# A change to a kernel

A Trainium2 kernel in raw Bass. Each change is traced through the code before it is run; then its result is given, and at the end why.

## The inputs

From the reference program:

~~~python
kernel_name = 'mk_lm_tower_d1_tok_ids768_r4_75bcf1'
~~~

The reference program's inputs, by name, type and shape:

~~~text
x: int32 [16, 128]
mask_BS_i1_0: int32 [16, 128]
L0_tok_token_emb: float32 [8000, 192]
L0_tok_pos_emb: float32 [128, 192]
L0_tok_type_emb: float32 [2, 192]
L0_tok_gamma: float32 [192]
L0_tok_beta: float32 [192]
L0_attn_W_qkv: float32 [192, 4608]
L0_attn_b_qkv: float32 [4608]
L0_attn_W_proj: float32 [1536, 192]
L0_attn_b_proj: float32 [192]
L0_ffn_ln1_g: float32 [192]
L0_ffn_ln1_b: float32 [192]
L0_ffn_in_w: float32 [576, 192]
L0_ffn_in_b: float32 [576]
L0_ffn_out_w: float32 [192, 192]
L0_ffn_out_b: float32 [192]
L0_ffn_mlp_w1: float32 [192, 768]
L0_ffn_mlp_b1: float32 [768]
L0_ffn_mlp_w2: float32 [768, 192]
L0_ffn_mlp_b2: float32 [192]
L0_ffn_ln2_g: float32 [192]
L0_ffn_ln2_b: float32 [192]
L0_ffn_gate_w: float32 [4, 192]
L0_ffn_gate_b: float32 [4]
L0_ffn_exp_w1: float32 [4, 192, 768]
L0_ffn_exp_b1: float32 [4, 768]
L0_ffn_exp_w2: float32 [4, 768, 192]
L0_ffn_exp_b2: float32 [4, 192]
~~~

## The kernel

This version passes the check below. Parts that the changes do not touch are left out, as marked.

~~~python
import numpy as np
from contextlib import ExitStack
import concourse.bass as bass
from concourse import mybir
from concourse.alu_op_type import AluOpType as ALU
F32 = mybir.dt.float32
F32R = mybir.dt.float32r
I32 = mybir.dt.int32
ACT = mybir.ActivationFunctionType
X = mybir.AxisListType.X
P = 128
BATCH, SEQ = 16, 128
TOKENS = BATCH * SEQ
TILES = TOKENS // P
D = 192
MAIN, TAIL = P, D - P
CHUNKS = 8
QKV = CHUNKS * D
GROUP = P // CHUNKS
GROUPS = P // GROUP
QUAD = 4
# ... lines 22 to 24 left out
NEXP = 4
FFNS = 1 + NEXP
class Signal:
    def __init__(self, sem, per_turn, before=0, lent=0, step=1):
        self.sem, self.per_turn, self.before, self.lent, self.step = sem, per_turn, before + lent, lent, step
    def lend(self, engine):
        engine.sem_inc(self.sem, self.lent * self.step)
    def at(self, turn, event):
        if isinstance(turn, int) and isinstance(event, int):
            value = (self.before + turn * self.per_turn + event + 1) * self.step
            assert value > 0
            return value
        return turn * (self.per_turn * self.step) + (self.before + event + 1) * self.step
class Steps:
    def __init__(self, engine, signal, turn, first=0, passed=None):
        self.engine, self.mark, self.turn, self.count, self.passed = engine, signal, turn, first, passed
    def then(self, instruction, settle=True):
# ... lines 42 to 45 left out
    def settle(self):
        self.engine.wait_ge(self.mark.sem, self.mark.at(self.turn, self.count - 1))
# ... lines 48 to 52 left out
    found, (slot, hi), filled = [], first, {}
# ... lines 54 to 83 left out
        last = nc.vector.bn_stats(stats[:, i, :], tile)
# ... lines 85 to 87 left out
        last = nc.vector.bn_aggr(moments[:, i, :], stats[:, i, :])
# ... lines 89 to 93 left out
    moments, rstd, both = norm["moments"], norm["rstd"][:, tiles], norm["both"][:, tiles]
# ... lines 95 to 104 left out
def mixer_input(nc, steps, norm, hin, part, unit):
# ... lines 106 to 113 left out
    else:
        steps.then(nc.vector.tensor_tensor(zn[:, :, 0:D], zn[:, :, 0:D], wide(norm["shift"]), ALU.add))
        nc.vector.tensor_copy(zn[:, :, D:D + TAIL], zn[:, :, MAIN:D]).then_inc(norm["zn_ready"], 1)
def attention(nc, keep, dram):
    UNIT = 2
    UNITS = TILES // UNIT
    UT = UNIT * P
    UG = UNIT * GROUPS
    QUADS = UG // QUAD
    RING = 4
    VCUT = 512
    VCUTS = QKV // VCUT
    PAIRS = CHUNKS // 2
    KTILES = CHUNKS + PAIRS
    EMBED_PARTS = 3 + ROOT_PARTS + 2
    with ExitStack() as ctx:
        sb = lambda name, shape, dt=F32: ctx.enter_context(nc.sbuf_tensor(f"attn_{name}", shape, dt))
        ps = lambda name, shape: ctx.enter_context(nc.psum_tensor(name, shape, F32))
        sem = lambda name: ctx.enter_context(nc.semaphore(f"attn_{name}"))
        w_q, w_k, w_v = keep["w_qkv"]
        w_out_main, w_out_pairs = keep["w_proj"]
        b_qk = sb("b_qk", [P, 2 * QKV // P])
        b_v = sb("b_v", [P, QKV])
# ... lines 137 to 145 left out
        xn = sb("xn", [P, UNIT, MAIN + 2 * TAIL])
        xt_hi, xt_lo, xt_twin_hi, xt_twin_lo = (sb(n, [P, UT], F32R) for n in ("xt_hi", "xt_lo", "xt_twin_hi", "xt_twin_lo"))
        q_main, k_main = (sb(n, [P, UG, P]) for n in ("q_main", "k_main"))
        q_tail, k_tail = (sb(n, [TAIL, UG, P]) for n in ("q_tail", "k_tail"))
        probs = sb("probs", [P, QUADS, QUAD, P])
        pt = sb("pt", [P, 2, QUAD, P])
        v_flat = sb("v_flat", [P, QKV])
        v_rows = sb("v_rows", [P, UNIT, GROUPS, D])
        mixed_rows = sb("mixed_rows", [P, KTILES, P])
        v_raw = v_rows[:, :, :, :].rearrange("p b g d -> p (b g d)")
        stage = [(sb(f"stage_main{i}", [P, QKV])[:, :], sb(f"stage_tail{i}", [TAIL, QKV])[:, :]) for i in range(2)]
        stage.append((v_raw[:, 0:QKV], v_raw[0:TAIL, QKV:2 * QKV]))
        neg_max = sb("neg_max", [P, QUADS, QUAD])
        sums = sb("sums", [P, QUADS, QUAD])
        inverse = sb("inverse", [P, QUADS, QUAD])
        stats = sb("stats", [P, UNIT, 6])
        moments = sb("moments", [P, UNIT, 2])
# ... lines 163 to 170 stand in the diff
        HIS_OF = {"X": 2}
        WAY_IN = " ".join(f"A{i}" for i in range(EMBED_PARTS)) + " N0 N1 N2 N3 N4 N5 X0 W0 V0 V1 V2 Q0 Q1 " + " ".join(f"A{EMBED_PARTS + i} Q{2 + 2 * i} Q{3 + 2 * i}" for i in range(EMBED_PARTS)) + " Q20 Q21 Q22 Q23"
        TURN = """S0 +N0 +N1 S1 +N2 I0 V3 +N3 +N4 V4 +N5 I1 S2 V5 +X0 S3 T0 +Q0 I2 I3 +Q1 T1 +Q2 M0 R0 -Z0 +Q3 +Q4 +Q5 M1 R1
                  -Z1 -Z2 +Q6 +B0 +Q7 T2 +Q8 +B1 +Q9 O0 +Q10 O1 T3 -Z3 -Z4 +Q11 +B2 O2 M2 R2 -Z5 -Z6 -Z7 +V0 O3 +Q12 F0 -Z8 -Z9 +Q13 M3 R3
                  -Z10 -Z11 -Z12 -Z13 -Z14 +V1 +Q14 +B3 +Q15 +V2 +Q16 +B4 O4 +Q17 +B5 +Q18 O5 +Q19 +B6 +Q20 +Q21 +B7 +Q22 +Q23 +B8 O6 O7 -Z15 F1"""
        plan = lambda steps, more=True, first=(0, 0): plan_of(steps, SLOTS_OF, HIS_OF, {"M": "T", "V": "X", "Q": "X"}, more, first)
        SLOTS_BEFORE = 2 + QK_SLOTS + VCUTS
        HIS_BEFORE = 2
        _, SLOTS, HIS = plan(TURN)
        assert SLOTS % RING == 0
        bank = lambda slot: (slot + SLOTS_BEFORE) % RING
        def qk_place(i):
            is_k, s = i < QK_SLOTS // 2, i % (QK_SLOTS // 2)
            bias = b_qk[:, s + is_k * QK_SLOTS // 2:s + is_k * QK_SLOTS // 2 + 1]
            return is_k, s if s < CHUNKS else None, 2 * (s - CHUNKS), bias
        def emptied_by(kind, i):
            if kind == "Q":
                return ("act",) if qk_place(i)[1] is not None else ("act", "dve")
            return ("act",) if kind == "T" else ("dve",)
        def emptied_events(steps):
            count, events = {"act": 0, "dve": 0}, {}
            for kind, i, slot, *_ in steps:
# ... lines 193 to 200 left out
        LAST_EVENTS, _ = emptied_events(plan(TURN, False)[0])
        WAY_EVENTS = {slot: {e: n - EMPTIED_BEFORE[e] for e, n in found.items()} for slot, found in WAY_EVENTS.items()}
        for slot in range(-RING, 0):
            assert WAY_EVENTS[slot] == {e: n - EMPTIED[e] for e, n in TURN_EVENTS[SLOTS + slot].items()}
        emptied = {"act": Signal(sem("act_emptied"), EMPTIED["act"], EMPTIED_BEFORE["act"]),
                   "dve": Signal(sem("dve_emptied"), EMPTIED["dve"], EMPTIED_BEFORE["dve"])}
        ring_filled = Signal(sem("ring_filled"), SLOTS, SLOTS_BEFORE)
        ring_hi = Signal(sem("ring_hi"), HIS, HIS_BEFORE)
        xn_ready = Signal(sem("xn_ready"), 1, 1)
        scored = Signal(sem("scored"), QUADS)
        max_ready = Signal(sem("max_ready"), QUADS)
        exps_ready = Signal(sem("exps_ready"), QUADS, lent=2)
        inverse_ready = Signal(sem("inverse_ready"), QUADS)
        probs_ready = Signal(sem("probs_ready"), QUADS)
        mixed = Signal(sem("mixed"), QUADS, lent=QUADS)
        mains_taken = Signal(sem("mains_taken"), QUADS, lent=1)
        tails_taken = Signal(sem("tails_taken"), QUADS, lent=1)
        out_filled = Signal(sem("out_filled"), UNIT, lent=1)
        out_read = Signal(sem("out_read"), UNIT, lent=UNIT)
        v_sent = Signal(sem("v_sent"), UNIT, 1, lent=1, step=16)
        v_rows_loaded = Signal(sem("v_rows_loaded"), UNIT, 1, step=16 * CHUNKS)
        residual_biased = Signal(sem("residual_biased"), 1)
        h1_stored = sem("h1_stored")
        ids_loaded, rows_loaded, pos_loaded = sem("ids_loaded"), sem("rows_loaded"), sem("pos_loaded")
        token_rows = [sem(f"token_rows{u}") for u in range(UNITS)]
        weights_loaded, weights_hi, weights_lo = ([sem(f"weights_{n}{i}") for i in range(3)] for n in ("loaded", "hi", "lo"))
        ident_ready, low_ready = sem("ident_ready"), sem("low_ready")
        pool_main = [sem(f"pool_main{i}") for i in range(3)]
        setup_step = Signal(sem("setup_step"), 0)
        emb_step = Signal(sem("emb_step"), 0)
# ... lines 231 to 233 left out
        dve_step = Signal(sem("dve_step"), NORM_STEPS, NORM_STEPS)
        block = ctx.enter_context(nc.Block())
        rows = lambda turn: slice(turn * UT, (turn + 1) * UT)
        tiles = lambda unit: slice(unit * UNIT, (unit + 1) * UNIT)
        W_Q, W_K, W_V = range(3)
        def main_lo_of(engine, i):
            main_hi, main_lo, _ = keep["w_qkv"][i]
            return engine.tensor_tensor(main_lo, stage[i][0], raw(main_hi), ALU.subtract)
        def tail_lo_of(engine, i):
            stack = keep["w_qkv"][i][2]
            return engine.tensor_tensor(stack[TAIL:P, :], stage[i][1], raw(stack[0:TAIL, :]), ALU.subtract)
        last_v = lambda i, more: [slot for kind, n, slot, _, _ in plan(TURN, more)[0] if (kind, n) == ("V", i)][0]
        class Place:
            last = False
        def wait_emptied(engine, turn, slot):
# ... lines 249 to 251 left out
            for name, event in events[slot].items():
                engine.wait_ge(emptied[name].sem, emptied[name].at(turn, event))
        def turns(do):
            Place.last = False
            walk(0, way_in, do)
            for turn in range(UNITS - 1):
                walk(turn, plan(TURN)[0], do)
            Place.last = True
            walk(UNITS - 1, plan(TURN, False)[0], do)
        @block.sync
        def _(sp):
            def move_v(turn, event, slot):
# ... lines 264 to 267 left out
                sp.wait_ge(mixed.sem, mixed.at(turn, {-1: -3, 0: -1, 1: 1}[event]))
                sp.dma_start(there, v_flat[:, :]).then_inc(v_sent.sem, 16)
                sp.wait_ge(v_sent.sem, v_sent.at(turn, event))
                apart(sp, keep["passed"])
                back = there.rearrange("(g t) (c d) -> c t g d", t=GROUP, c=CHUNKS)
                for c in range(CHUNKS):
                    sp.dma_start(v_rows[c * GROUP:(c + 1) * GROUP, b, :, :], back[c]).then_inc(v_rows_loaded.sem, 16)
            def store(turn):
                sp.wait_ge(out_read.sem, out_read.at(turn, UNIT - 1))
                sp.dma_start(dram["h1"][rows(turn), :].rearrange("(b p) d -> p b d", p=P), h[:, tiles(turn), :]).then_inc(h1_stored, 16)
            def load_weights(i):
                main, tail = stage[i]
                cut = dram["w_qkv"][:, i * QKV:(i + 1) * QKV]
                sp.dma_start(main, cut[0:MAIN, :]).then_inc(weights_loaded[i], 16)
                sp.dma_start(tail, cut[MAIN:D, :]).then_inc(weights_loaded[i], 16)
# ... lines 283 to 299 left out
        def _(pool):
            def gather(unit):
                for t in range(unit * UNIT, (unit + 1) * UNIT):
                    nc.gpsimd.indirect_dma_start(h[:, t, :], None, dram["token_emb"],
                                                 bass.IndirectOffsetOnAxis(ap=ids[:, 0, t:t + 1], axis=0)).then_inc(token_rows[unit], 16)
# ... lines 305 to 318 left out
            weight_lows(W_K)
# ... lines 320 to 323 left out
            for part, (to, of) in enumerate(((slice(0, P), slice(0, MAIN)), (slice(0, TAIL), slice(MAIN, D)), (slice(TAIL, P), slice(MAIN, D)))):
# ... lines 325 to 330 left out
            nc.gpsimd.tensor_tensor(mix_stack[:, :], mix_raw[:, 1, :], raw(mix_half[:, :]), ALU.subtract)
            def normalise(turn, n, slot, hi, source):
                pool.wait_ge(inverse_ready.sem, inverse_ready.at(turn, n))
                apart(pool, keep["passed"])
                for j in range(QUAD):
                    last = nc.gpsimd.tensor_scalar(probs[:, n, j, :], probs[:, n, j, :], inverse[:, n, j:j + 1],
                                                   float(D) ** -0.5, ALU.mult, ALU.mult)
# ... lines 338 to 344 stand in the diff
                wait_emptied(pe, turn, slot - RING)
            def transposes(turn, _, slot, hi, source):
                pe.wait_ge(xn_ready.sem, xn_ready.at(turn, event_of(slot)))
                if slot < 0:
                    pe.wait_ge(ident_ready, 2)
                for part in range(2):
# ... lines 351 to 354 left out
            def project_qk(turn, i, slot, hi, source):
                is_k, s = i < QK_SLOTS // 2, i % (QK_SLOTS // 2)
                w_hi, w_lo, w_stack = w_k if is_k else w_q
                cols = slice(s * P, (s + 1) * P)
                if i == 0:
                    wait_emptied(pe, turn, source)
                if slot < 0 and s == 0:
                    pe.wait_ge(weights_lo[W_K if is_k else W_Q], 1)
                slot_free(turn, slot)
                passes = ((w_hi, xt_hi), (w_hi, xt_lo), (w_lo, xt_hi), (w_stack, xt_twin_hi), (w_stack, xt_twin_lo))
                for k, (w, x) in enumerate(passes):
                    last = nc.tensor.matmul(ring[:, bank(slot), 0:UT], w[:, cols], x[:, :], start=k == 0, stop=k == 4)
                last.then_inc(ring_filled.sem, 1)
            def project_v(turn, i, slot, hi, source):
                w_hi, w_lo, w_stack = w_v
                b, s = divmod(i, VCUTS)
                tile, cols = slice(b * P, (b + 1) * P), slice(s * VCUT, (s + 1) * VCUT)
                if i == 0:
                    wait_emptied(pe, turn, source)
# ... lines 374 to 377 left out
                for k, (x, w) in enumerate(passes):
                    last = nc.tensor.matmul(ring[:, bank(slot), :], x[:, tile], w[:, cols], start=k == 0, stop=k == 4)
                last.then_inc(ring_filled.sem, 1)
            def scores(turn, n, slot, hi, source):
                if n == 0:
                    wait_emptied(pe, turn, -1)
                if n < UNIT:
                    pe.wait_ge(out_read.sem, out_read.at(turn, n - UNIT))
                pe.wait_ge(exps_ready.sem, exps_ready.at(turn, n - 2))
                groups = range(n * QUAD, (n + 1) * QUAD)
                for j, g in enumerate(groups):
                    nc.tensor.matmul(ps_scores[:, n % 2, j, :], q_main[:, g, :], k_main[:, g, :], start=j == 0, stop=False)
                for j, g in enumerate(groups):
                    last = nc.tensor.matmul(ps_scores[:, n % 2, j, :], q_tail[:, g, :], k_tail[:, g, :], start=False, stop=j == QUAD - 1)
                last.then_inc(scored.sem, 1)
            def turn_probs(turn, n, slot, hi, source):
                pe.wait_ge(probs_ready.sem, probs_ready.at(turn, n))
                slot_free(turn, slot)
                for j in range(QUAD):
                    last = nc.tensor.transpose(ring[:, bank(slot), j * P:(j + 1) * P], probs[:, n, j, :], keep["ident"][:, :])
                last.then_inc(ring_filled.sem, 1)
            def mix(turn, n, slot, hi, source):
                b = n // (QUADS // UNIT)
                pe.wait_ge(v_rows_loaded.sem, v_rows_loaded.at(turn, b - 1))
                wait_emptied(pe, turn, source)
                pe.wait_ge(mains_taken.sem, mains_taken.at(turn, n - 1))
                apart(pe, keep["passed"])
# ... lines 405 to 416 stand in the diff
                if part == 0:
                    pe.wait_ge(mains_taken.sem, mains_taken.at(turn, (b + 1) * (QUADS // UNIT) - 1))
                    pe.wait_ge(tails_taken.sem, tails_taken.at(turn, (b + 1) * (QUADS // UNIT) - 1))
                    if b == 0:
                        pe.wait_ge(keep["w_proj_loaded"], 32)
                    pe.wait_ge(exps_ready.sem, exps_ready.at(turn, QUADS - UNIT + b))
                for c in range(part * KTILES // OUTS, (part + 1) * KTILES // OUTS):
                    w = w_out_main[:, c] if c < CHUNKS else w_out_pairs[:, c - CHUNKS]
                    last = nc.tensor.matmul(out_of(b), mixed_rows[:, c, :], w, start=c == 0, stop=c == KTILES - 1)
                if part == OUTS - 1:
                    last.then_inc(out_filled.sem, 1)
            turns({"S": scores, "V": project_v, "X": transposes, "T": turn_probs, "Q": project_qk, "M": mix, "O": project_out})
        def spread(tensor, c):
            return tensor[:, :, c * GROUP:(c + 1) * GROUP]
# ... lines 431 to 441 stand in the diff
                signal.lend(act)
            def weight_his(i):
                main_hi, _, stack = keep["w_qkv"][i]
                main, tail = stage[i]
                act.wait_ge(weights_loaded[i], 32)
                nc.scalar.activation(main_hi, main, ACT.Copy)
                nc.scalar.activation(stack[0:TAIL, :], tail, ACT.Copy).then_inc(weights_hi[i], 1)
            def split_x(turn, _, slot, hi, source):
                for part, to in enumerate((xt_hi, xt_twin_hi)):
                    act.wait_ge(ring_filled.sem, ring_filled.at(turn, slot + part))
                    nc.scalar.activation(to[:, :], ring[:, bank(slot + part), 0:UT], ACT.Copy).then_inc(ring_hi.sem, 1)
            def take_qk(turn, i, slot, hi, source):
# ... lines 454 to 456 left out
                act.wait_ge(ring_filled.sem, ring_filled.at(turn, slot))
                if main is not None:
                    last = nc.scalar.activation(spread(k_main if is_k else q_main, main), from_ring(slot), ACT.Identity, bias=bias)
                else:
                    last = nc.scalar.activation(spread(k_tail if is_k else q_tail, pair), from_ring(slot, 0), ACT.Identity, bias=bias[0:TAIL, :])
                last.then_inc(emptied["act"].sem, 1)
            def exps(turn, n, slot, hi, source):
                act.wait_ge(max_ready.sem, max_ready.at(turn, n))
                for j in range(QUAD):
                    last = nc.scalar.activation(probs[:, n, j, :], ps_scores[:, n % 2, j, :], ACT.Exp,
                                                bias=neg_max[:, n, j:j + 1], accum_out=sums[:, n, j:j + 1])
                last.then_inc(exps_ready.sem, 1)
            def turned_probs(turn, n, slot, hi, source):
                act.wait_ge(ring_filled.sem, ring_filled.at(turn, slot))
                act.wait_ge(mixed.sem, mixed.at(turn, n - 2))
                nc.scalar.activation(pt[:, n % 2, :, :], ring[:, bank(slot), :].rearrange("p (j k) -> p j k", j=QUAD), ACT.Copy).then_inc(emptied["act"].sem, 1)
            def take_mains(turn, n, slot, hi, source):
                b = n // (QUADS // UNIT)
# ... lines 475 to 481 stand in the diff
            act.dma_start(beta[:, :], dram["beta"].to_broadcast([P, D])).then_inc(rows_loaded, 16)
            act.dma_start(b_qk[:, :], dram["b_qk"]).then_inc(biases_loaded, 16)
            act.dma_start(b_v[:, :], dram["b_v"].to_broadcast([P, QKV])).then_inc(biases_loaded, 16)
            act.dma_start(b_proj[:, :], dram["b_proj"].to_broadcast([P, D])).then_inc(biases_loaded, 16)
            for row, name in (("gain", "ln1_g"), ("shift", "ln1_b")):
                act.dma_start(keep["norm"][row][:, :], dram[name].to_broadcast([P, D])).then_inc(keep["ln1_loaded"], 16)
            weight_his(W_V)
            weight_his(W_Q)
            turns({"S": exps, "X": split_x, "T": turned_probs, "Q": take_qk, "R": take_mains, "W": lambda *_: weight_his(W_K)})
        @block.vector
        def _(dve):
            steps = Steps(dve, setup_step, 0)
            steps.then(nc.vector.memset(keep["low_rows"][0:TAIL, :], 0.0))
            steps.then(nc.vector.memset(keep["low_rows"][TAIL:P, :], 1.0))
            dve.sem_inc(low_ready, 1)
            dve.wait_ge(ids_loaded, 16)
            steps.then(nc.vector.tensor_copy(type_id[:, :], ids[:, 1, :]))
            dve.wait_ge(pos_loaded, 32)
# ... lines 500 to 525 left out
            def embed_first(turn, i, slot, hi, source):
                embed(*divmod(i, EMBED_PARTS))
            def embed_next(turn, part, slot, hi, source):
                if turn + 2 < UNITS:
                    embed(turn + 2, part)
            def query_lows(turn, i, slot, hi, source):
# ... lines 532 to 534 left out
            def norm(turn, part, slot, hi, source):
# ... lines 536 to 549 left out
            def split_x(turn, _, slot, hi, source):
                for part, (to, of) in enumerate(((xt_lo, xt_hi), (xt_twin_lo, xt_twin_hi))):
                    dve.wait_ge(ring_hi.sem, ring_hi.at(turn, hi + part))
                    nc.vector.tensor_tensor(to[:, :], ring[:, bank(slot + part), 0:UT], raw(of[:, :]), ALU.subtract).then_inc(emptied["dve"].sem, 1)
            def take_qk(turn, i, slot, hi, source):
# ... lines 555 to 557 left out
                dve.wait_ge(ring_filled.sem, ring_filled.at(turn, slot))
                nc.vector.tensor_scalar(spread(k_tail if is_k else q_tail, pair + 1), from_ring(slot, 1), bias[TAIL:P, :], None,
                                        ALU.add).then_inc(emptied["dve"].sem, 1)
            def biased_v(turn, i, slot, hi, source):
                b, s = divmod(i, VCUTS)
                if s == 0:
                    event = (-1 if slot < 0 else 1) if b == 0 else 0
                    dve.wait_ge(v_sent.sem, v_sent.at(turn, event - 1))
                    if event == -1:
                        dve.wait_ge(biases_loaded, 48)
                cols = slice(s * VCUT, (s + 1) * VCUT)
                dve.wait_ge(ring_filled.sem, ring_filled.at(turn, slot))
                nc.vector.tensor_tensor(v_flat[:, cols], ring[:, bank(slot), :], b_v[:, cols], ALU.add).then_inc(emptied["dve"].sem, 1)
            def row_max(turn, n, slot, hi, source):
                dve.wait_ge(scored.sem, scored.at(turn, n))
                nc.vector.tensor_reduce(out=neg_max[:, n, :], in_=ps_scores[:, n % 2, :, :], op=ALU.max, axis=X, negate=True).then_inc(max_ready.sem, 1)
            def invert(turn, n, slot, hi, source):
                dve.wait_ge(exps_ready.sem, exps_ready.at(turn, n))
                nc.vector.reciprocal(inverse[:, n, :], sums[:, n, :]).then_inc(inverse_ready.sem, 1)
            def take_tails(turn, n, slot, hi, source):
                b = n // (QUADS // UNIT)
# ... lines 579 to 585 stand in the diff
                if part < 3:
                    if part == 0:
                        dve.wait_ge(out_read.sem, out_read.at(turn, -1))
                    mine = range(part * MIX_UNIT, (part + 1) * MIX_UNIT)
                    moments_of(nc, mix_steps, norm["stats"], norm["moments"][:, mine.start:mine.stop, :], [h[:, t, :] for t in mine])
                elif part < 3 + TWICE_PARTS:
                    twice_normed(nc, mix_steps, norm, part - 3, slice(0, 3 * MIX_UNIT))
                else:
                    if part == 3 + TWICE_PARTS:
                        dve.wait_ge(keep["ln1_loaded"], 32)
                    mixer_input(nc, mix_steps, norm, keep["hin"], part - 3 - TWICE_PARTS, 0)
            def finish(turn, b, slot, hi, source):
                t = turn * UNIT + b
                if b == 0:
                    nc.vector.tensor_tensor(h[:, tiles(turn), :], h[:, tiles(turn), :], wide(b_proj), ALU.add).then_inc(residual_biased.sem, 1)
                dve.wait_ge(residual_biased.sem, residual_biased.at(turn, 0))
                dve.wait_ge(out_filled.sem, out_filled.at(turn, b))
                nc.vector.tensor_tensor(h[:, t, :], out_of(b), h[:, t, :], ALU.add).then_inc(out_read.sem, 1)
            turns({"A": embed_first, "B": embed_next, "W": query_lows, "N": norm, "S": row_max, "I": invert, "V": biased_v, "X": split_x, "Q": take_qk, "R": take_tails, "F": finish, "Z": mixer_norm})
def mixer(nc, keep, dram):
    UNIT = MIX_UNIT
    UNITS = TILES // UNIT
    UT = UNIT * P
    RING = 4
    STRIPS = P // 32
    SETS = HEADS // STRIPS
    WIDE = SETS * P
    PAIR = 2 * HD
    with ExitStack() as ctx:
        sb = lambda name, shape, dt=F32: ctx.enter_context(nc.sbuf_tensor(f"mix_{name}", shape, dt))
        ps = lambda name, shape: ctx.enter_context(nc.psum_tensor(f"mix_{name}", shape, F32))
        sem = lambda name: ctx.enter_context(nc.semaphore(f"mix_{name}"))
# ... lines 618 to 621 left out
        even, odd = sb("even", [P, 1]), sb("odd", [P, 1])
        lane = sb("lane", [P, 1], I32)
        hin = keep["hin"]
        norm = keep["norm"]
        zn = norm["zn"]
# ... lines 627 to 632 left out
        pt = sb("pt", [P, STRIPS, SETS, P])
# ... lines 634 to 675 left out
        bank = lambda step, i, part=0: slot_of[step, i, part] % RING
# ... lines 677 to 680 left out
        scored, max_ready, exps_ready = sem("scored"), sem("max_ready"), sem("exps_ready")
        turned, spread, mixed, out_filled = sem("turned"), sem("spread"), sem("mixed"), sem("out_filled")
# ... lines 683 to 686 left out
        dve_setup = Signal(sem("dve_setup"), 0)
        dve_norm = Signal(sem("dve_norm"), 0)
# ... lines 689 to 691 left out
        for (step, i, part), slot in slot_of.items():
# ... lines 693 to 713 left out
        def _(pool):
# ... lines 715 to 717 left out
            for f in range(FFNS):
                w1_hi, _, _, w2 = keep["ffn"][f]
                if f:
                    pool.wait_ge(weights_lo, 3 * f)
                for half_rows in range(2):
                    pool.dma_start(stage[half_rows * TAIL:(half_rows + 1) * TAIL, 1, :], dram["w1"][f, MAIN:D, :]).then_inc(stage_loaded, 16)
                pool.dma_start(stage[:, 0, :], dram["w1"][f, 0:MAIN, :]).then_inc(stage_loaded, 16)
# ... lines 725 to 730 left out
        def _(pe):
            def slot_free(step, i, part=0):
                slot = slot_of[step, i, part]
                if slot >= RING:
                    for signal, count in emptied[slot - RING]:
                        pe.wait_ge(signal, count)
            def transposes(unit):
                pe.wait_ge(norm["zn_ready"], unit + 1)
# ... lines 739 to 741 left out
                        last = nc.tensor.transpose(ring[:, bank("X", unit, part), b * P:(b + 1) * P], zn[:, b, part * P:(part + 1) * P], keep["ident"][:, :])
                    last.then_inc(x_filled, 1)
            def project_qk(i):
# ... lines 745 to 748 left out
                cols = slice(s * P, (s + 1) * P)
                passes = ((w_hi, zt_hi, 0), (w_hi, zt_lo, 0), (w_lo, zt_hi, 0), (w_stack, zt_hi, 1), (w_stack, zt_lo, 1))
                for k, (w, z, part) in enumerate(passes):
                    last = nc.tensor.matmul(ring[:, bank("Q", i), :], w[:, cols], z[:, part, :], start=k == 0, stop=k == 4)
# ... lines 753 to 759 left out
                    last = nc.tensor.matmul(ring[:, bank("V", i), 0:D], z[:, part, tile], w[:, 3 * P:3 * P + D], start=k == 0, stop=k == 4)
                last.then_inc(v_filled, 1)
            def scores(t):
# ... lines 763 to 768 left out
                if t:
                    pe.wait_ge(exps_ready, 2 * t)
# ... lines 771 to 777 left out
            def turn_probs(t):
                for i in range(STRIPS):
                    if i % 2 == 0:
                        pe.wait_ge(exps_ready, 2 * t + i // 2 + 1)
                    slot_free("T", t, i)
                    for s in range(SETS):
                        last = nc.tensor.transpose(ring[:, bank("T", t, i), s * P:(s + 1) * P], probs[:, i, s, :], keep["ident"][:, :])
# ... lines 785 to 791 left out
                        last = nc.tensor.matmul(ring[32 * i:32 * i + 32, bank("I", t), s * P:(s + 1) * P], wide, keep["ident"][:, :], start=True, stop=True)
                last.then_inc(spread, 1)
            def mix(t):
# ... lines 795 to 803 left out
                        last = nc.tensor.matmul(ring[rows, bank("A", t), s * P:(s + 1) * P], v_pad[:, unit % 2, b, i * SETS + s, :], pt[:, i, s, :], start=True, stop=True)
                last.then_inc(mixed, 1)
            def project_out(t):
# ... lines 807 to 812 left out
                last.then_inc(out_filled, 1)
            walk_order({"X": transposes, "Q": project_qk, "V": project_v, "S": scores, "T": turn_probs, "I": spread_inverse, "A": mix, "O": project_out})
        @block.scalar
        def _(act):
# ... lines 817 to 820 left out
            def split_z(unit):
                for part in range(2):
                    act.wait_ge(x_filled, 2 * unit + part + 1)
                    nc.scalar.activation(zt_hi[:, part, :], ring[:, bank("X", unit, part), :], ACT.Copy).then_inc(zt_hi_ready, 1)
            def take_qk(i):
# ... lines 826 to 837 left out
                nc.scalar.activation(k_tail[TAIL:P, unit % 2, :, :], by_tile, ACT.Identity, scale=odd[TAIL:P, 0:1], bias=b_odd[TAIL:P, 2:3]).then_inc(tail_ready, 1)
            def exps(t):
                for i in range(STRIPS):
# ... lines 841 to 843 left out
                    if i % 2:
                        last.then_inc(exps_ready, 1)
            def take_inverse(t):
                act.wait_ge(spread, t + 1)
                nc.scalar.activation(inverse_rows[:, :, :], ring[:, bank("I", t), 0:WIDE].rearrange("p (s k) -> p s k", k=P), ACT.Copy).then_inc(rows_ready, 1)
            def turned_probs(t):
                for i in range(STRIPS):
                    act.wait_ge(turned, STRIPS * t + i + 1)
                    nc.scalar.activation(pt[:, i, :, :], ring[:, bank("T", t, i), 0:WIDE].rearrange("p (s k) -> p s k", k=P), ACT.Copy).then_inc(pt_ready, 1)
            walk_order({"X": split_z, "Q": take_qk, "S": exps, "T": turned_probs, "I": take_inverse})
        @block.vector
        def _(dve):
# ... lines 856 to 887 left out
            def split_weights(i):
# ... lines 889 to 891 left out
                to, of, hi = ((w1_lo[:, :], stage[:, 0, :], w1_hi[:, :]), (w1_stack[:, :], stage[:, 1, :], w1_half[:, :]),
                              (w2[:, :, 1, :], stage2[:, :, :], w2[:, :, 0, :]))[part]
                nc.vector.tensor_tensor(to, of, raw(hi), ALU.subtract).then_inc(weights_lo, 1)
            def split_z(unit):
                for part in range(2):
                    dve.wait_ge(zt_hi_ready, 2 * unit + part + 1)
                    nc.vector.tensor_tensor(zt_lo[:, part, :], ring[:, bank("X", unit, part), :], raw(zt_hi[:, part, :]), ALU.subtract).then_inc(zt_ready, 1)
            def take_qk(i):
# ... lines 900 to 904 left out
                if s == 1:
                    by_tile = of.rearrange("p (b k) -> p b k", k=P)
                    nc.vector.tensor_scalar(k_main[:, unit % 2, :, 0, :], by_tile, b_qk[:, 1:2], even[:, 0:1], ALU.add, ALU.mult)
                    nc.vector.tensor_scalar(k_main[:, unit % 2, :, 1, :], by_tile, b_qk[:, 1:2], odd[:, 0:1], ALU.add, ALU.mult).then_inc(main_ready, 1)
# ... lines 909 to 912 left out
            def take_v(i):
# ... lines 914 to 919 left out
                nc.vector.tensor_tensor(v_pad[:, unit % 2, b, :, 0:HD], by_head(ring[:, bank("V", i), 0:D]), by_head(b_v[:, :]), ALU.add).then_inc(v_ready, 1)
            def row_max(t):
                for i in range(STRIPS):
                    dve.wait_ge(scored, STRIPS * t + i + 1)
                    nc.vector.tensor_reduce(out=neg_max[:, i, :], in_=ps_scores[:, i, 0:WIDE].rearrange("p (s k) -> p s k", k=P),
                                            op=ALU.max, axis=X, negate=True).then_inc(max_ready, 1)
            def invert(t):
                dve.wait_ge(exps_ready, 2 * t + 2)
                nc.vector.reciprocal(inverse[:, :, :], sums[:, :, :]).then_inc(inverse_ready, 1)
            def normalise(t):
                by_set = ring[:, bank("A", t), 0:WIDE].rearrange("p (s k) -> p s k", k=P)
                dve.wait_ge(mixed, t + 1)
                dve.wait_ge(rows_ready, t + 1)
                if t:
                    dve.wait_ge(out_filled, t)
                nc.vector.tensor_tensor(context[:, :, :], by_set, inverse_rows[:, :, :], ALU.mult).then_inc(context_ready, 1)
            def add_out(t):
                dve.wait_ge(out_filled, t + 1)
                nc.vector.tensor_tensor(hin[:, t, :], ring[:, bank("O", t), 0:D], hin[:, t, :], ALU.add).then_inc(out_added, 1)
            walk_order({"N": mixer_rows, "L": last_unit, "W": split_weights, "X": split_z, "Q": take_qk, "V": take_v, "S": row_max, "I": invert, "A": normalise, "O": add_out})
def experts(nc, keep, dram):
    UNIT = 4
    UNITS = TILES // UNIT
    UT = UNIT * P
    RING = 4
    LAG = 2
    SETS = 3
    with ExitStack() as ctx:
        sb = lambda name, shape, dt=F32: ctx.enter_context(nc.sbuf_tensor(f"ffn_{name}", shape, dt))
        ps = lambda name, shape: ctx.enter_context(nc.psum_tensor(f"ffn_{name}", shape, F32))
        sem = lambda name: ctx.enter_context(nc.semaphore(f"ffn_{name}"))
# ... lines 951 to 954 left out
        g_hi, g_lo, g_half, g_stack = (sb(f"gate_{n}", [P, NEXP], F32R) for n in ("hi", "lo", "half", "stack"))
        b_gate = sb("b_gate", [P, NEXP])
        earlier = sb("earlier", [P, NEXP, NEXP])
# ... lines 958 to 962 left out
        xt_hi, xt_lo = ([sb(f"xt_{n}{k}", [P, 2, UT], F32R) for k in range(SETS)] for n in ("hi", "lo"))
# ... lines 964 to 974 left out
        exps = sb("exps", [P, UNIT, NEXP])
# ... lines 976 to 986 left out
        after = {}
# ... lines 988 to 1026 left out
        bank = lambda step, i: slot_of[step, i] % RING
# ... lines 1028 to 1035 left out
        dve_norm, dve_gate = Signal(sem("dve_norm"), 0), Signal(sem("dve_gate"), 0)
        pool_biases = Signal(sem("pool_biases"), 0)
# ... lines 1038 to 1042 left out
        for (step, i), slot in slot_of.items():
# ... lines 1044 to 1057 left out
        def _(sp):
# ... lines 1059 to 1068 left out
        def _(pool):
# ... lines 1070 to 1093 left out
        def _(pe):
            def slot_free(step, i):
                slot = slot_of[step, i]
                if slot >= RING:
                    signal, count = emptied[slot - RING]
                    pe.wait_ge(signal, count)
# ... lines 1100 to 1129 left out
            def layer1(i):
                u, f, c = chunks[i]
                w1_hi, w1_lo, w1_stack, _ = keep["ffn"][f]
# ... lines 1133 to 1137 left out
                cols = slice(c * P, (c + 1) * P)
# ... lines 1139 to 1157 left out
        def _(act):
# ... lines 1159 to 1164 left out
            def split_x(i):
# ... lines 1166 to 1175 left out
                nc.scalar.activation(xt_hi[k][:, part, :], of, ACT.Copy).then_inc(xt_hi_ready, 1)
            def gate_halves(_):
                act.wait_ge(gate_loaded, 48)
                nc.scalar.activation(g_hi[:, :], raw_gate[:, 0, :], ACT.Copy)
                nc.scalar.activation(g_half[:, :], raw_gate[:, 1, :], ACT.Copy, scale=keep["low_rows"][:, 0:1]).then_inc(gate_hi, 1)
            def layer1(i):
# ... lines 1182 to 1191 left out
                nc.scalar.activation(hid_hi[:, i % 3, :], gelu[:, i % 2, :], ACT.Copy).then_inc(hi_ready, 1)
            def gate_exp(u):
                act.wait_ge(logits_ready, u + 1)
                nc.scalar.activation(exps[:, :, :], logits[:, :, :], ACT.Exp).then_inc(gate_exps, 1)
            walk_order({"X": split_x, "GW": gate_halves, "L1": layer1, "EXP": gate_exp})
        @block.vector
        def _(dve):
# ... lines 1199 to 1203 left out
            def split_x(i):
# ... lines 1205 to 1252 left out
            def finish(out):
# ... lines 1254 to 1279 left out
            def norm(i):
# ... lines 1281 to 1295 left out
def tower(nc, given, out, scratch):
    dram = {**given, **scratch, "out": out}
    with ExitStack() as ctx:
        sb = lambda name, shape, dt=F32: ctx.enter_context(nc.sbuf_tensor(name, shape, dt))
        keep = {"ident": sb("ident", [P, P]), "low_rows": sb("low_rows", [P, 1]), "passed": ctx.enter_context(nc.semaphore("passed"))}
        keep["w_mix"] = tuple(sb(f"w_mix_{x}", [P, 3 * D], F32R) for x in ("hi", "lo", "stack"))
        keep["hin"] = sb("hin", [P, TILES, D])
        keep["ln1_loaded"] = ctx.enter_context(nc.semaphore("ln1_loaded"))
        part = lambda name, shape: sb(f"norm_{name}", shape)
        keep["norm"] = {"scratch": [part(n, [P, TILES]) for n in ("half", "guess", "work", "spread", "second")],
                        "stats": part("stats", [P, MIX_UNIT, 6]), "moments": part("moments", [P, TILES, 2]),
                        "rstd": part("rstd", [P, TILES]), "both": part("both", [P, TILES]), "zn": part("zn", [P, MIX_UNIT, MAIN + 2 * TAIL]),
                        "gain": part("gain", [P, D]), "shift": part("shift", [P, D]),
                        "zn_ready": ctx.enter_context(nc.semaphore("zn_ready")), "step": Signal(ctx.enter_context(nc.semaphore("norm_step")), 0)}
        with ExitStack() as weights:
            wb = lambda name: weights.enter_context(nc.sbuf_tensor(name, [P, QKV], F32R))
            keep["w_qkv"] = [(wb(f"w_{x}_hi")[:, :], wb(f"w_{x}_lo")[:, :], wb(f"w_{x}_stack")[:, :]) for x in "qkv"]
            keep["w_proj"] = tuple(weights.enter_context(nc.sbuf_tensor(f"w_proj_{x}", [P, n, D], F32)) for x, n in (("main", CHUNKS), ("pairs", CHUNKS // 2)))
# ... lines 1314 to 1319 left out
        experts(nc, keep, dram)
def host_layout(inputs):
    a = {k: np.asarray(v) for k, v in inputs.items()}
    ids = np.stack([a["x"].T, a["mask_BS_i1_0"].T], axis=1).reshape(P, 2 * TILES)
    chunk = np.arange(QKV).reshape(CHUNKS, D)
    order = np.concatenate([chunk[:, :MAIN].ravel(), chunk[:, MAIN:].ravel()])
    w, b = a["L0_attn_W_qkv"], a["L0_attn_b_qkv"]
# ... lines 1327 to 1332 stand in the diff
    v_order = np.concatenate([np.arange(HD) + HD * h for h in place])
    qk_order = np.concatenate([np.arange(P), D + np.arange(P), np.arange(P, D), D + np.arange(P, D)])
    w_mix = np.concatenate([w_in[:, qk_order], w_in[:, 2 * D + v_order]], axis=1)
    w_mix_out = np.zeros((len(strips), 2 * HD, 3, D), np.float32)
    w_mix_out[:, :HD] = a["L0_ffn_out_w"].T[v_order].reshape(len(strips), 3, HD, D).transpose(0, 2, 1, 3)
    given = {
# ... lines 1339 to 1346 stand in the diff
        "ln1_g": a["L0_ffn_ln1_g"][None], "ln1_b": a["L0_ffn_ln1_b"][None],
        "ln2": np.stack([np.concatenate([row[part] for row in [a[name]] for part in (slice(k * MAIN, MAIN + k * TAIL),) * (1 + k)])
                         for name in ("L0_ffn_ln2_g", "L0_ffn_ln2_b") for k in range(2)], axis=1),
        "w1": np.concatenate([a["L0_ffn_mlp_w1"][None], a["L0_ffn_exp_w1"]]),
        "w2": np.concatenate([a["L0_ffn_mlp_w2"][None], a["L0_ffn_exp_w2"]]),
        "b1": np.concatenate([a["L0_ffn_mlp_b1"][None], a["L0_ffn_exp_b1"]]).reshape(FFNS * HC, P).T,
        "b2": np.concatenate([a["L0_ffn_mlp_b2"][None], a["L0_ffn_exp_b2"]]).reshape(1, FFNS * D),
        "w_gate": a["L0_ffn_gate_w"].T, "b_gate": a["L0_ffn_gate_b"][None],
    }
    return {k: np.ascontiguousarray(v) for k, v in given.items()}
def kernel(**inputs):
# ... lines 1358 to 1365 left out
    scratch["v"] = [internal(f"v_rows{i}", (P, QKV)) for i in range(2)]
    tower(nc, aps, out, scratch)
    ran = run_bass_kernel_spmd(nc, [{f"in_{k}": v for k, v in given.items()}], core_ids=[0])
    return ran.results[0]["out"].reshape(BATCH, SEQ, D)
~~~

## The check

Each version is built for the chip and then run in the instruction-level simulator with its race detector on. The run must end, and the outputs must be finite and agree with the reference within bounds. A version can fail by a data race, a semaphore race, a deadlock, NaN or inf, wrong values, a read of memory that it has not written, or a refusal by the build. The simulator fills memory that was never written with NaN and refuses most reads of bytes that still belong to an earlier tile. The race detector takes semaphore waits and drains, with what follows from them, as order. Queue order serves between TensorE's matmuls and transposes, except in the row-tile case below; on another engine it does not order a compute instruction's write after an earlier compute instruction's read, whatever the distance. It also counts as data races, when nothing orders them, two engines on one PSUM bank and 32-partition quadrant, reads included; two matmuls from different row tiles of one tiling mode into one bank and quadrant; and two Pool instructions in which different Q7 cores both read or both write the same 16 partitions, the cores being counted from each operand's start partition. A wait on an engine's compute instruction covers its earlier compute instructions. Most reads of SBUF or PSUM bytes last written under another tensor's name are refused, padding included.

## Change 1, to the kernel above

~~~diff
--- before.py
+++ after.py
@@ -163,8 +163,7 @@
         half, guess, rstd, work = (sb(n, [P, UNIT]) for n in ("half", "guess", "rstd", "work"))
         ring = ps("ring", [P, RING, 512])
         ps_scores = ps("ps_scores", [P, 2, QUAD, P])
-        ps_mixed = ps("ps_mixed", [P, QUAD, P])
-        ps_pairs = ps("ps_pairs", [P, 512])
+        ps_mixed = ps("ps_mixed", [P, 2, QUAD, P])
         QK_SLOTS = 2 * QKV // P
         OUTS = 4
         SLOTS_OF = {"V": 1, "T": 1, "X": 2, "Q": 1}
@@ -338,7 +337,6 @@
                 last.then_inc(probs_ready.sem, 1)
             turns({"I": normalise})
         out_of = lambda b: ps_scores[:, b, :, :].rearrange("p j k -> p (j k)")[:, 0:D]
-        pairs_of = lambda part: ps_pairs[part, 0:QUAD * PAIRS * GROUP].rearrange("p (j k) -> p j k", j=QUAD)
         @block.tensor
         def _(pe):
             def slot_free(turn, slot):
@@ -405,12 +403,8 @@
                 pe.wait_ge(tails_taken.sem, tails_taken.at(turn, n - 1))
                 groups = range(n * QUAD - b * GROUPS, (n + 1) * QUAD - b * GROUPS)
                 for j, g in enumerate(groups):
-                    nc.tensor.matmul(ps_mixed[:, j, :], v_rows[:, b, g, 0:MAIN], pt[:, n % 2, j, :], start=True, stop=True)
-                for j, g in enumerate(groups):
-                    by_side = pt[:, n % 2, j, :].rearrange("p (c o t) -> p o c t", o=2, t=GROUP)
-                    for odd in range(2):
-                        out = pairs_of(slice(odd * TAIL, (odd + 1) * TAIL))[:, j, :].rearrange("p (c t) -> p c t", t=GROUP)
-                        last = nc.tensor.matmul(out, v_rows[:, b, g, MAIN:D], by_side[:, odd], start=True, stop=True)
+                    for side, cols in enumerate((slice(0, MAIN), slice(TAIL, D))):
+                        last = nc.tensor.matmul(ps_mixed[:, side, j, :], v_rows[:, b, g, cols], pt[:, n % 2, j, :], start=True, stop=True)
                 last.then_inc(mixed.sem, 1)
             def project_out(turn, i, slot, hi, source):
                 b, part = divmod(i, OUTS)
@@ -431,11 +425,11 @@
         def from_ring(slot, half=None):
             part = slice(0, P) if half is None else slice(half * TAIL, (half + 1) * TAIL)
             return ring[part, bank(slot), 0:UT].rearrange("p (g t) -> p g t", t=GROUP)
-        def o_place(n, tails):
-            at, kinds = (n % (QUADS // UNIT)) * QUAD * GROUP, slice(CHUNKS, KTILES) if tails else slice(0, CHUNKS)
-            return mixed_rows[:, kinds, at:at + QUAD * GROUP].rearrange("p c (j t) -> p j c t", t=GROUP)
-        def from_mixed(tails):
-            return (pairs_of(slice(0, P)) if tails else ps_mixed[:, :, :]).rearrange("p j (c t) -> p j c t", t=GROUP)
+        def o_place(n, part, kinds):
+            at = (n % (QUADS // UNIT)) * QUAD * GROUP
+            return mixed_rows[part, kinds, at:at + QUAD * GROUP].rearrange("p c (j t) -> p j c t", t=GROUP)
+        def from_mixed(part, side, odd):
+            return ps_mixed[part, side, :, :].rearrange("p j (c o t) -> p j o c t", o=2, t=GROUP)[:, :, odd]
         @block.scalar
         def _(act):
             for signal in (exps_ready, mixed, mains_taken, tails_taken, out_filled, out_read, v_sent):
@@ -475,7 +469,9 @@
                 if n % (QUADS // UNIT) == 0:
                     act.wait_ge(out_filled.sem, out_filled.at(turn, b - 1))
                 act.wait_ge(mixed.sem, mixed.at(turn, n))
-                nc.scalar.activation(o_place(n, False), from_mixed(False), ACT.Copy).then_inc(mains_taken.sem, 1)
+                for odd in range(2):
+                    last = nc.scalar.activation(o_place(n, slice(0, P), slice(odd * PAIRS, (odd + 1) * PAIRS)), from_mixed(slice(0, P), 1 - odd, odd), ACT.Copy)
+                last.then_inc(mains_taken.sem, 1)
             act.dma_start(pos[:, :], dram["pos_emb"]).then_inc(pos_loaded, 16)
             act.dma_start(types[:, :, :], dram["type_emb"].rearrange("a d -> (a d)").unsqueeze(0).to_broadcast([P, 2 * D]).rearrange("p (a d) -> p a d", a=2)).then_inc(pos_loaded, 16)
             act.dma_start(gamma[:, :], dram["gamma"].to_broadcast([P, D])).then_inc(rows_loaded, 16)
@@ -579,7 +575,10 @@
                 if n % (QUADS // UNIT) == 0:
                     dve.wait_ge(out_filled.sem, out_filled.at(turn, b - 1))
                 dve.wait_ge(mixed.sem, mixed.at(turn, n))
-                nc.vector.tensor_copy(o_place(n, True), from_mixed(True)).then_inc(tails_taken.sem, 1)
+                for odd in range(2):
+                    part = slice(odd * TAIL, (odd + 1) * TAIL)
+                    last = nc.vector.tensor_copy(o_place(n, part, slice(CHUNKS, KTILES)), from_mixed(part, odd, odd))
+                last.then_inc(tails_taken.sem, 1)
             mix_steps = Steps(dve, keep["norm"]["step"], 0, passed=keep["passed"])
             def mixer_norm(turn, part, slot, hi, source):
                 norm = keep["norm"]
@@ -1327,6 +1326,7 @@
     w_qkv = np.concatenate([w[:, order], w[:, QKV + order], w[:, 2 * QKV:]], axis=1)
     b_qk = np.concatenate([b[order], b[QKV + order]]).reshape(2 * QKV // P, P).T
     w_proj = a["L0_attn_W_proj"].reshape(CHUNKS, D, D)
+    w_even, w_odd = w_proj[0::2], w_proj[1::2]
     w_in, b_in = a["L0_ffn_in_w"].T, a["L0_ffn_in_b"]
     strips = range(P // 32)
     place = [h for i in strips for h in (2 * i, 2 * i + 1, 8 + 2 * (i % 2) + i // 2)]
@@ -1339,8 +1339,8 @@
         "ids": ids, "token_emb": a["L0_tok_token_emb"], "type_emb": a["L0_tok_type_emb"], "pos_emb": a["L0_tok_pos_emb"],
         "gamma": a["L0_tok_gamma"][None], "beta": a["L0_tok_beta"][None],
         "w_qkv": w_qkv, "b_qk": b_qk, "b_v": b[None, 2 * QKV:],
-        "w_proj_main": w_proj[:, :MAIN].transpose(1, 0, 2).reshape(MAIN, QKV),
-        "w_proj_tail": w_proj[:, MAIN:].reshape(CHUNKS // 2, P, D).transpose(1, 0, 2).reshape(P, QKV // 2),
+        "w_proj_main": np.concatenate([w_even[:, TAIL:], w_odd[:, :MAIN]]).transpose(1, 0, 2).reshape(MAIN, QKV),
+        "w_proj_tail": np.concatenate([w_even[:, :TAIL], w_odd[:, MAIN:]], axis=1).transpose(1, 0, 2).reshape(P, QKV // 2),
         "b_proj": a["L0_attn_b_proj"][None],
         "w_mix": w_mix, "w_mix_out": w_mix_out.reshape(P, 3 * D), "b_mix_qk": b_in[qk_order].reshape(3, P).T,
         "b_mix_v": b_in[None, 2 * D + v_order], "b_mix_out": a["L0_ffn_out_b"][None],
~~~

### Trace

1. The diff, hunk by hunk.
 - PSUM: `ps_mixed` grows from `[P, QUAD, P]` to `[P, 2, QUAD, P]`, and `ps_pairs` goes.
 - `pairs_of` is removed.
 - `mix`: per group, two matmuls (side 0 with v columns 0:128, side 1 with 64:192) replace one main matmul and two tail matmuls. `mixed` still gets one increment.
 - `o_place` and `from_mixed` get new arguments: partition slice and kinds for the first; partition slice, side, parity for the second.
 - `take_mains` (ScalarE): two activations per quad over 128 partitions, increment of `mains_taken` on the second.
 - `take_tails` (VectorE): two `tensor_copy` of 64 partitions each, increment of `tails_taken` on the second.
 - Host: `w_even`, `w_odd`; `w_proj_main` and `w_proj_tail` are rearranged.

2. PSUM space. `ring` is 4 x 512 fp32, which is 4 banks. `ps_scores` is 2 x 4 x 128 fp32, 2 banks. New `ps_mixed` is 2 x 512 fp32 = 4096 bytes per partition, 2 banks. The total is 8 banks, equal to the old 4+2+1+1. Each side is exactly one 2 KiB bank, whichever banks they land on.

3. Matmul legality. The stationary `v_rows[:, b, g, 64:192]` has 128 columns, inside D = 192. The moving `pt[:, n % 2, j, :]` has 128 columns. The output `ps_mixed[:, side, j, :]` is 128 x 128 fp32, 512 bytes inside one bank. Every matmul has `start=True, stop=True`, so clearing the bank's bits harms no open sum: none of the four j regions accumulates later. All writes come from TensorE on full-height tiles (K = 128), so two row tiles do not meet.

4. Does side 1 hold the right dims? Output partition p of side 0 is v dim p; of side 1 it is v dim 64 + p. The query columns split as `(c o t)` with c = 4, o = 2, t = 16, so chunk = 2c + o.
 Mains: odd = 0 reads side `1 - 0 = 1`, even chunks, dims 64..191, into kinds 0..3. odd = 1 reads side 0, odd chunks, dims 0..127, into kinds 4..7.
 The host gives `np.concatenate([w_even[:, TAIL:], w_odd[:, :MAIN]])`: (4,128,192) twice, so (8,128,192), transposed to (128,8,192) and reshaped to 128 x 1536. Kinds 0..3 meet even rows 64..191, kinds 4..7 odd rows 0..127. The two agree.

5. Tails. odd = 0: partitions 0..63, side 0, even chunks, dims 0..63. odd = 1: partitions 64..127, side 1, odd chunks, dims 64+64..191 = 128..191. Both go to kinds 8..11. The host tail is `[w_even[:, :TAIL], w_odd[:, MAIN:]]` on axis 1, (4,128,192), then (128,4,192). Partition 0..63 is even rows 0..63, and 64..127 is odd rows 128..191. Together each chunk has all 192 dims once. Values are right if the reads are.

6. Access shapes. `from_mixed` gives p, j, c, t = (part, 4, 4, 16) after the `o` index. `o_place` gives `mixed_rows[part, kinds, at:at+64]` as p, j, c, t = (part, 4, 4, 16). Four dims on both sides, as many as the removed form had. Partition starts are 0 and 64, equal for input and output. fp32 PSUM reads are allowed on both engines.

7. Write-after-read on `ps_mixed` by TensorE. Mix n waits `mains_taken.at(turn, n - 1)` and `tails_taken.at(turn, n - 1)`. With lent=1 and QUADS = UG / QUAD = 16/4 = 4, turn 0, n = 0 waits value 1 on each (the loan); n = 3 waits 4; turn 1, n = 0 waits 5. The increments sit on the last of two instructions, and a wait on an engine's compute instruction covers its earlier compute instructions. So both engines have left both banks before the next mix. No deadlock: the counts per quad are unchanged at one.

8. `mixed_rows` reuse. For n even (QUADS/UNIT = 2) both engines wait `out_filled.at(turn, b - 1)` before the first write. For n odd, the columns `at` = 64..127 are fresh and the projection that read the earlier contents has already been waited on by n - 1. Projection waits the last `mains_taken` and `tails_taken` of the tile. ScalarE writes kinds 0..7, VectorE 8..11: disjoint bytes. This closes.

9. Can ScalarE and VectorE now be in one PSUM bank and quadrant together? Before, ScalarE read `ps_mixed` and VectorE read `ps_pairs`, separate banks. Now, for one n:
 - ScalarE instruction 1: side 1 bank, partitions 0..127.
 - ScalarE instruction 2: side 0 bank, partitions 0..127.
 - VectorE instruction 1: side 0 bank, partitions 0..63.
 - VectorE instruction 2: side 1 bank, partitions 64..127.
 The start is staggered: first pair in banks 1 and 0, second pair in banks 0 and 1. The Trainium skill's PSUM page states that ScalarE and VectorE on the same bank and quadrant collide, reads against reads included, even at disjoint columns, with wrong data for readers.

10. What orders ScalarE 1 (side 1, quadrants 2 and 3) against VectorE 2 (side 1, quadrants 2 and 3)? Take turn 0, n = 0. ScalarE's waits: `out_filled.at(0, -1)` = 1, which is the loan, and `mixed.at(0, 0)` = 0 + 4 + 0 + 0 + 1 = 5. VectorE's waits are the same two values. Between its two copies VectorE has no wait at all. `take_tails` contains no wait on `mains_taken`, and `take_mains` none on `tails_taken`. The activation costs and the copy costs differ, and nothing keeps them in step: if VectorE's first copy of 64 x 256 elements ends before ScalarE's first activation does, both read side 1.

11. Could an indirect chain order them? The only consumer of both counts is TensorE at mix n + 1 or projection, which is after both. In TURN the steps run `M0 R0 -Z0 +Q3`: R0 follows the mix on both engines, so each engine's read needs only TensorE's mix result and its own earlier work. For VectorE to be ordered after ScalarE's R0 it would have to wait, before its own R0, on an event of ScalarE after R0; the walk puts both R0 at the same place, and neither printed body has such a wait. The same holds for n = 1, 2, 3 and for the last turn. The pair ScalarE 2 against VectorE 1 on side 0, quadrants 0 and 1, is unordered in the same way.

12. Is the body of the two functions complete on the page? `take_mains` and `take_tails` are shown from `b = n // (QUADS // UNIT)` to their increments through the diff hunks, so no unseen line stands inside them. The walk's skipping is left out but only calls these functions.

13. Weighing. Values, space, counts and handshakes with TensorE close. One thing stays open: two engines reading one bank and quadrant of `ps_mixed` with no semaphore between them, at the first quad of the first turn. The detector counts reads of that sort and goes by semaphore order, so the lucky stagger of the first pair does not help. The forecast is a data race in the form of a PSUM bank conflict between `take_mains` and `take_tails`.

Verdict before the run: it fails with a data race (chance of passing: 5 in 100).

### Result

The version failed with a data race.

~~~text
PsumBankConflict: PSUM bank conflict (core 0): Activation READ(ps_mixed) and the earlier DVE READ(ps_mixed) both use PSUM bank 7, partitions 64-95, and nothing orders them: the earlier instruction is DVE instruction #125 and engine Activation is only synchronized with DVE instructions through #121.
Prior Instruction I-4375 : DVE TensorCopy out=[dt.float32@attn_mixed_rows_set+99328:[[1536, 64], [16, 4], [128, 4], [1, 16]]] in=[dt.float32@ps_mixed_set+66064:[[1024, 64], [32, 16], [1, 16]]]  update:S[attn_tails_taken]++1
Current Instruction I-3443 : ACT Activation wait:S[attn_mixed]>=5 out=[dt.float32@attn_mixed_rows_set:[[1536, 128], [16, 4], [128, 4], [1, 16]]] in=[dt.float32@ps_mixed_set+512:[[1024, 128], [32, 16], [1, 16]], 0, 1, 0] func=ActivationFunctionType.Copy 
~~~

## Trying a fix

Step 10 found this pair. I-3443 starts at 512: ScalarE's first activation, side 1. I-4375 starts at 66064 = 64 x 1024 + 512 + 16: VectorE's second copy, side 1. Both read bank 7; `mixed` >= 5 orders neither. The later-walking `take_tails` must wait for `take_mains` of the same quad.

~~~diff
--- before.py
+++ after.py
@@ -576,4 +576,5 @@
                     dve.wait_ge(out_filled.sem, out_filled.at(turn, b - 1))
                 dve.wait_ge(mixed.sem, mixed.at(turn, n))
+                dve.wait_ge(mains_taken.sem, mains_taken.at(turn, n))
                 for odd in range(2):
                     part = slice(odd * TAIL, (odd + 1) * TAIL)
~~~

`mains_taken.at(0, 0)` is 2: the loan plus quad 0's increment, on ScalarE's second activation. It thus covers both reads before VectorE's first, on both sides. Mix n + 1 already waits for both engines. ScalarE's R step waits on `out_filled` and `mixed`, never on VectorE's same step, so no cycle shows. No count or space changes. The remaining risk is a second fault that the first hid. Chance of passing: 90 in 100.

The patched version passed the check.

The pass confirms that ordering the two drains removes the reported fault and that no other fault shows; the patched version was not run on a chip. The wait cures both shared banks. It gives up all overlap of the drains, even of the first pair, which reads different banks. "The later-walking `take_tails` must wait" is wrong twice: both R steps stand at one place in the walk, and the reverse order, or one bank per engine, would also serve.

## Why change 1 failed

The PSUM page of the Trainium skill gives the rule: two engines on one bank and quadrant need an order, even when both read disjoint columns. Before the change, separate banks protected the drains, `ps_mixed` for ScalarE and `ps_pairs` for VectorE.

On a chip (not run) the reads collide only when they overlap in time. The skill page measured ScalarE-read with VectorE-read raising `PSUM_COLLISION`, mostly with wrong data, so harm is real.

The trace in hindsight. The forecast was right, and for the true cause. Steps 9 and 10 decided it, and both hold: they found the pair that the message reports.

The numbers of steps 2, 7 and 10 hold when recounted: 8 banks, `mixed` 5, `mains_taken` waits 1, 4 and 5, and 256 elements per partition in a tail copy.

Step 12 is sound about the printed bodies. Step 11's claim about the walk touches left-out lines; the message settles it for this pair. The patched version keeps the change's matmuls, drains and host layout and adds only a wait, so its pass supports steps 4 to 6. The message does not show the second pair, on side 0; the added wait orders that one as well.

To carry over. When a change merges two PSUM tensors that ScalarE and VectorE drained separately, list for each instruction the bank and quadrants it reads, and require that drains on the two engines with no order between them never share one, disjoint columns and read-only access notwithstanding.
